# A change to a kernel

A Trainium2 kernel in raw Bass. Each change is traced through the code before it is run; then its result is given, and at the end why.

## The inputs

From the reference program:

~~~python
kernel_name = 'mk_decoder_preln_d1_seqx_r8_1f55f2'
~~~

The reference program's inputs, by name, type and shape:

~~~text
x: float32 [4, 256, 256]
ctx_512: float32 [4, 1601, 64]
L0_attn_wq: float32 [2048, 256]
L0_attn_wk: float32 [512, 256]
L0_attn_wv: float32 [512, 256]
L0_attn_wo: float32 [256, 2048]
L0_xattn_Wq: float32 [256, 256]
L0_xattn_Wkv_expand: float32 [512, 64]
L0_xattn_Wout: float32 [256, 256]
L0_ffn_w_gate: float32 [256, 1024]
L0_ffn_w_up: float32 [256, 1024]
L0_ffn_w_down: float32 [1024, 256]
~~~

## The kernel

This version passes the check below. Parts that the changes do not touch are left out, as marked.

~~~python
from contextlib import ExitStack
import numpy as np
import concourse.bass as bass
from concourse import mybir
ALU = mybir.AluOpType
# ... lines 6 to 11 stand in the diff
KT = D // P
TT = S // P
H, KV, HD = 32, 8, 64
R = H // KV
HALF = HD // 2
WIN = 32
QB = 32
NQB = S // QB
WK = QB + WIN
PAIRS = KV // 2
GROUPS = KV // 4
QG = GROUPS * R
RG = QG + GROUPS
XH, XD, L = 16, 16, 64
HG = XH * XD // P
# ... lines 27 to 32 stand in the diff
EPS = 1e-5
# ... lines 34 to 47 stand in the diff
        n = NEXT_USES.index(name)
        return n % NM, n // NM
    last = isinstance(b, int) and b == B - 1
    n = (LAST_USES if last else USES).index(name)
    before = len([m for m in range(len(NEXT_USES)) if m % NM == n % NM])
    per = len([m for m in range(len(USES)) if m % NM == n % NM])
# ... lines 54 to 57 left out
def build(nc, x, ctxT, wqk, wv, wo, xwq, xwk, xwv, xwo, wgu, wd, trig, masks, ident, rowmask, out):
    es = ExitStack()
    with es:
        def sb(name, shape, dt=F32):
            return es.enter_context(nc.sbuf_tensor(name, shape, dt))
        def sem(name):
            return es.enter_context(nc.semaphore(name))
        wqk_sb = sb("wqk_sb", [P, KT, RG, 2, P])
        wv_sb = sb("wv_sb", [P, KT, KV * HD])
        wo_sb = sb("wo_sb", [P, PAIRS, R, D])
        xwq_sb = sb("xwq_sb", [P, KT, D])
# ... lines 69 to 75 stand in the diff
        mask_f = sb("mask_f", [P, 2 * WK + P])
        ident_sb = sb("ident_sb", [P, P])
# ... lines 78 to 95 stand in the diff
        total = sb("total", [P, ND, 8])
        inv = sb("inv", [P, ND, 8])
        pT = sb("pT", [P, 2, 512])
        ctx_sb = sb("ctx_sb", [L, S])
        k2T = sb("k2T", [P, HG, S])
# ... lines 101 to 110 stand in the diff
        s_ident = sem("s_ident")
        s_trig = sem("s_trig")
        s_masks = sem("s_masks")
# ... lines 114 to 121 stand in the diff
        s_zero = sem("s_zero")
        s_cbf = sem("s_cbf")
# ... lines 124 to 127 left out
        s_var = sem("s_var")
        s_rstd = sem("s_rstd")
# ... lines 130 to 135 stand in the diff
        s_exp = sem("s_exp")
        s_sum = sem("s_sum")
        s_inv = sem("s_inv")
        s_norm = sem("s_norm")
# ... lines 140 to 146 left out
        s_mag = sem("s_mag")
        s_beats = sem("s_beats")
# ... lines 149 to 152 left out
        def bank(name, b):
            k, _ = ring_use(name, b)
            return ps[:, BANK_M + k, :]
        def half_banks(name, b):
            return bank(name, b).rearrange("p (t n) -> p t n", t=2)
        def wait_filled(eng, name, b):
            k, n = ring_use(name, b)
            eng.wait_ge(s_filled[k], n + 1)
# ... lines 161 to 172 stand in the diff
            def load_x(b):
                return x[b].rearrange("(t p) d -> p t d", p=P)
            sp.dma_start(x_ln[:], load_x(0)).then_inc(s_xln, 16)
            sp.dma_start(ident_sb[:], ident).then_inc(s_ident, 16)
            for g in (QG, QG + 1):
                sp.dma_start(wqk_sb[:, :, g], wqk[:, :, g]).then_inc(s_wk, 16)
            sp.dma_start(trig_sb[:], trig).then_inc(s_trig, 16)
            sp.dma_start(wv_sb[:], wv).then_inc(s_wv, 16)
            for g in range(0, QG, 2):
                sp.dma_start(wqk_sb[:, :, g:g + 2], wqk[:, :, g:g + 2]).then_inc(s_wq, 16)
            sp.dma_start(mask_f[:], masks).then_inc(s_masks, 16)
            sp.dma_start(rowmask_sb[:], rowmask).then_inc(s_masks, 16)
            sp.dma_start(xwk_sb[:], xwk).then_inc(s_xw, 16)
            sp.dma_start(xwv_sb[:], xwv).then_inc(s_xw, 16)
            sp.dma_start(ctx_sb[:], ctxT[0]).then_inc(s_ctx, 16)
            sp.dma_start(x_res[:], load_x(0)).then_inc(s_xres, 16)
# ... lines 189 to 201 stand in the diff
                if b + 1 < B:
                    sp.wait_ge(s_out, 16 * (b + 1))
                    sp.dma_start(x_res[:], load_x(b + 1)).then_inc(s_xres, 16)
            sp.wait_ge(s_out, 16 * B)
        @block.tensor
        def _(pe):
            def claim(name, b):
# ... lines 209 to 221 stand in the diff
                claim(name, b)
                o = half_banks(name, b)
                for half in range(2):
                    for k in range(KT):
                        mm = pe.matmul(o[:, half, :], wqk_sb[:, k, g, half, :], xnT[:, 0, k, :],
                                       start=(k == 0), stop=(k == KT - 1))
                mm.then_inc(filled(name, b), 1)
            def v_tile(name, b, t):
                claim(name, b)
                for k in range(KT):
                    mm = pe.matmul(bank(name, b), xnT[:, 0, k, t * P:(t + 1) * P], wv_sb[:, k, :],
                                   start=(k == 0), stop=(k == KT - 1))
                mm.then_inc(filled(name, b), 1)
            def unit_scores(b, i):
# ... lines 236 to 255 left out
                else:
# ... lines 257 to 268 left out
                    mm = pe.matmul(o, q2T[:, h0 // HPT, tile * P:(tile + 1) * P],
                                   k2d[:, h0 // HPT, h0 % HPT:h0 % HPT + n, 0:(tile + 1) * P],
                                   start=False, stop=True, skip_group_check=True)
                mm.then_inc(s_score, 1)
            def unit_transpose(b, i):
                u = UNITS * b + i
                pe.wait_ge(s_norm, u + 1)
                if not (isinstance(b, int) and u < 2):
                    pe.wait_ge(s_pT, u - 1)
                for c in range(4):
                    mm = pe.transpose(ps[:, BANK_PT + i % 2, c * P:(c + 1) * P],
                                      prob[:, i % ND, c * P:(c + 1) * P], ident_sb[:])
                mm.then_inc(s_tr, 1)
            def unit_values(b, i):
                u = UNITS * b + i
                pe.wait_ge(s_pT, u + 1)
# ... lines 285 to 292 stand in the diff
                        pe.wait_ge(s_oT, NQB * b + i)
                    for p in range(PAIRS):
                        mm = pe.matmul(ps[:, BANK_O, p * P:(p + 1) * P], vb[:, i, p, :], pT_i[:, p, :],
                                       start=True, stop=True)
# ... lines 297 to 303 stand in the diff
                    for pair in range(2 - tile):
                        quad = (h0 + 2 * pair) % HPT // 2
                        o = ps[32 * quad:32 * quad + 32, BANK_O, :].rearrange("p (g s) -> p g s", g=HG)
                        n = 0
                        for h in range(2):
                            for kt in range(tile + 1):
                                c = (2 * pair + h) if tile == 0 else 2 * h + kt
                                mm = pe.matmul(o[:, h0 // HPT, tile * P:(tile + 1) * P],
# ... lines 312 to 314 left out
                mm.then_inc(s_av, 1)
            def window_out(b, t):
                if t == 0:
                    claim("wo", b)
                pe.wait_ge(s_oT, NQB * b + NQB // TT * (t + 1))
                n = 0
                for p in range(PAIRS):
                    for r in range(R):
                        mm = pe.matmul(half_banks("wo", b)[:, t, :], qs[:, p, t * P:(t + 1) * P, r],
                                       wo_sb[:, p, r, :], start=(n == 0), stop=(n == H // 2 - 1))
# ... lines 325 to 332 stand in the diff
                                   start=True, stop=True)
                mm.then_inc(filled("xk", b), 1)
                claim("xv", b)
                for t in range(TT):
                    mm = pe.matmul(half_banks("xv", b)[:, t, :], ctx_sb[:, t * P:(t + 1) * P], xwv_sb[:],
                                   start=True, stop=True)
                mm.then_inc(filled("xv", b), 1)
            def cross_q(b):
                claim("xq", b)
                wait_drained(pe, "ln2", b)
                for g in range(HG):
                    for k in range(KT):
                        mm = pe.matmul(half_banks("xq", b)[:, g, :], xwq_sb[:, k, g * P:(g + 1) * P],
                                       xnT[:, 1, k, :], start=(k == 0), stop=(k == KT - 1))
                mm.then_inc(filled("xq", b), 1)
            def cross_out(b):
                claim("out", b)
                pe.wait_ge(s_o2T, b + 1)
                for t in range(TT):
                    for g in range(HG):
                        mm = pe.matmul(half_banks("out", b)[:, t, :], o2T[:, g, t * P:(t + 1) * P],
                                       xwo_sb[:, g, :], start=(g == 0), stop=(g == HG - 1))
                mm.then_inc(filled("out", b), 1)
            def gate_up(b, c, j):
                for w, name in enumerate(("gate", "up")):
# ... lines 358 to 366 stand in the diff
                    claim("down", b)
                for j in range(4):
                    pe.wait_ge(s_kept, 4 * (FC * b + c) + j + 1)
                    for t in range(TT):
                        mm = pe.matmul(half_banks("down", b)[:, t, :], hidden[:, c, j, t * P:(t + 1) * P],
                                       wd_sb[:, c * 4 + j, :], start=(c == 0 and t == 0 and j == 0),
                                       stop=(c == FC - 1 and j == 3), skip_group_check=True)
                if c == FC - 1:
                    mm.then_inc(filled("down", b), 1)
            def batch(b, more):
# ... lines 377 to 386 stand in the diff
                        wait_drained(pe, "ln1", b)
                        rope_group("k0", b, QG)
                    if i == 9:
# ... lines 390 to 407 stand in the diff
                    if LAG_T <= i < XU + LAG_T:
                        unit_transpose(b, NQB + i - LAG_T)
                    if i in X_FILL and more:
# ... lines 411 to 431 stand in the diff
            rope_group("k1", None, QG + 1)
            pe.wait_ge(s_wv, 16)
            v_tile("v0", None, 0)
            v_tile("v1", None, 1)
            pe.wait_ge(s_wq, 16 * (QG // 2))
            for g in range(QG):
                rope_group(f"q{g}", None, g)
            pe.wait_ge(s_cbf, 2)
# ... lines 440 to 452 stand in the diff
                dve.wait_ge(s_stats, n)
                for t in range(TT):
                    ins = dve.bn_aggr(moments[:, which, t, :], stats[:, which, t, :])
                ins.then_inc(s_mom, 1)
                dve.wait_ge(s_mom, n)
# ... lines 458 to 465 stand in the diff
                wait_filled(dve, name, b)
                if n > 2:
                    dve.wait_ge(s_addP, pool_sums(n - 2))
# ... lines 469 to 477 stand in the diff
                cos, sin = rope[:, ring, 0], rope[:, ring, 1]
                if g < QG:
                    G, r = g // R, g % R
                    for up in range(2):
                        rows = slice(64 * up, 64 * up + 64)
                        ins = dve.tensor_tensor(qs[64:128, 2 * G + up, :, r], cos[rows, 1, :], sin[rows, 0, :],
                                                ALU.add)
                else:
                    G = g - QG
                    for i in range(4):
                        rows = slice(32 * i, 32 * i + 32)
                        to = 64 + 32 * (i % 2)
                        ins = dve.tensor_tensor(kd[to:to + 32, 2 * G + i // 2, i % 2, WIN:], cos[rows, 1, :],
                                                sin[rows, 0, :], ALU.add)
                ins.then_inc(s_addV, 1)
            def unit_shape(i):
                return dict(g=8 if i < NQB else (4 if i - NQB < XU0 else 2))
            def unit_max(b, i):
# ... lines 496 to 499 left out
                if i >= NQB:
                    dve.tensor_reduce(mx[:, i % ND, 0:g], src, AX.X, ALU.max, negate=True).then_inc(s_max, 1)
                    return
                dve.tensor_reduce(mx[:, i % ND, 0:g], src, AX.X, ALU.max).then_inc(s_max, 1)
# ... lines 504 to 506 left out
                dve.tensor_tensor(prob[:, i % ND, :].rearrange("p (g k) -> p g k", g=g), src,
                                  mx[:, i % ND, 0:g].unsqueeze(2).broadcast_to([P, g, 512 // g]),
                                  ALU.subtract).then_inc(s_sub, 1)
            def unit_sum(b, i):
# ... lines 511 to 517 left out
                    dve.wait_ge(s_sum, NQB * b + i + 1)
# ... lines 519 to 526 stand in the diff
            def chunk_values(b, c, j):
                wait_filled(dve, f"up{c}{j}", b)
                wait_drained(dve, f"gate{c}{j}", b)
                h = hidden[:, c, 2 * j:2 * j + 2, :]
                dve.tensor_tensor(h, h, half_banks(f"up{c}{j}", b), ALU.mult)\
                   .then_inc(drained(f"up{c}{j}", b), 1)
            def sparsify(b, c):
                n = FC * b + c + 1
                dve.wait_ge(s_mag, n)
                dve.tensor_tensor(beats[:, 0:2, :], mag[:, 0::2, :], mag[:, 1::2, :], ALU.is_ge)
                dve.tensor_tensor(beats[:, 2:4, :], mag[:, 0:2, :], mag[:, 2:4, :], ALU.is_ge)
                dve.tensor_tensor(beats[:, 4, :], mag[:, 0, :], mag[:, 3, :], ALU.is_ge)
                dve.tensor_tensor(beats[:, 5, :], mag[:, 1, :], mag[:, 2, :], ALU.is_ge).then_inc(s_beats, 1)
                dve.wait_ge(s_beats, n)
                b01, b23, b02, b13, b03, b12 = (beats[:, k, :] for k in range(6))
                dve.tensor_tensor(part[:, 0:2, :], beats[:, 2:4, :], beats[:, 4:6, :], ALU.add)
                dve.tensor_tensor(part[:, 2, :], b02, b12, ALU.add)
                dve.tensor_tensor(part[:, 3, :], b13, b03, ALU.add).then_inc(s_part, 1)
                dve.wait_ge(s_part, n)
                dve.tensor_tensor(wins[:, 0, :], part[:, 0, :], b01, ALU.add)
                dve.tensor_tensor(wins[:, 1, :], part[:, 1, :], b01, ALU.subtract)
                dve.tensor_tensor(wins[:, 2, :], b23, part[:, 2, :], ALU.subtract)
                dve.tensor_tensor(wins[:, 3, :], part[:, 3, :], b23, ALU.add).then_inc(s_wins, 1)
                dve.wait_ge(s_wins, n)
                for j, (op, least) in enumerate(((ALU.is_ge, 2.0), (ALU.is_ge, 1.0), (ALU.is_ge, 0.0),
                                                 (ALU.is_le, 1.0))):
                    dve.scalar_tensor_tensor(hidden[:, c, j, :], wins[:, j, :], least, hidden[:, c, j, :],
                                             op, ALU.mult).then_inc(s_kept, 1)
            def add_out(b):
                wait_filled(dve, "down", b)
                dve.tensor_tensor(x_res[:], half_banks("down", b), x_res[:], ALU.add)\
                   .then_inc(drained("down", b), 1)
            def next_group(name, b, g, k):
                n = RG * (b + 1) + k
# ... lines 561 to 574 stand in the diff
                        next_group("k0", b, QG, 1)
                    if i == 10 and more:
                        next_group("k1", b, QG + 1, 2)
                wait_filled(dve, "wo", b)
                dve.wait_ge(s_xres, 16 * (b + 1))
# ... lines 580 to 586 stand in the diff
                for i in range(XU + LAG_V):
                    if i < XU:
                        unit_max(b, NQB + i)
                    if 1 <= i <= XU:
# ... lines 591 to 610 stand in the diff
            layer_norm(x_ln, 0, 1)
# ... lines 612 to 616 left out
            for g in range(GROUPS):
                rope_group(f"k{g}", None, QG + g, g + 1)
                rope_sums(f"k{g}", None, QG + g, g + 1)
# ... lines 620 to 625 stand in the diff
                batch(b, b + 1 < B)
        @block.gpsimd
        def _(pool):
            def inverse_root(which, n):
                pool.wait_ge(s_var, n)
                pool.tensor_tensor(rstd[:, which, :], vareps[:, which, :], power[:], ALU.pow).then_inc(s_rstd, 1)
            def rope_sums(name, b, g, n):
                wait_drained(pool, name, b)
                ring = (n - 1) % 2
                cos, sin = rope[:, ring, 0], rope[:, ring, 1]
                done = pool_sums(n - 1)
                if g < QG:
                    G, r = g // R, g % R
                    for up in range(2):
                        if done + up:
                            pool.wait_ge(s_addP, done + up)
                        rows = slice(64 * up, 64 * up + 64)
                        pool.tensor_tensor(qs[0:64, 2 * G + up, :, r], cos[rows, 0, :], sin[rows, 1, :],
                                           ALU.subtract).then_inc(s_addP, 1)
                else:
                    G = g - QG
                    for i in range(4):
                        if done + i:
                            pool.wait_ge(s_addP, done + i)
                        rows = slice(32 * i, 32 * i + 32)
                        to = 32 * (i % 2)
                        pool.tensor_tensor(kd[to:to + 32, 2 * G + i // 2, i % 2, WIN:], cos[rows, 0, :],
                                           sin[rows, 1, :], ALU.subtract).then_inc(s_addP, 1)
            def unit_norm(b, i):
# ... lines 655 to 658 left out
                pool.tensor_tensor(p, p, inv[:, i % ND, 0:g].unsqueeze(2).broadcast_to([P, g, 512 // g]),
                                   ALU.mult).then_inc(s_norm, 1)
            def next_group(name, b, g, k):
                rope_sums(name, b, g, RG * (b + 1) + k)
            def after_sums(b, k):
                pool.wait_ge(s_addP, pool_sums(RG) * (b + 1) + pool_sums(k))
            def batch(b, more):
                after_sums(b, 0)
                for i in range(NQB):
                    if i == 1 and more:
                        inverse_root(0, 3 * b + 2)
                    unit_norm(b, i)
                if more:
                    pool.wait_ge(s_norm, UNITS * b + NQB)
                    next_group("k0", b, QG, 1)
                    next_group("k1", b, QG + 1, 2)
                    after_sums(b, 2)
                inverse_root(1, 3 * b + (3 if more else 2))
# ... lines 677 to 681 left out
                for i in range(XU + LAG_V):
                    if 1 <= i <= XU:
                        unit_norm(b, NQB + i - 1)
                    if i in X_FILL and more:
                        pool.wait_ge(s_norm, UNITS * b + NQB + min(i, XU))
                        g = X_FILL[i]
                        next_group(f"q{g}", b, g, 3 + g)
                        after_sums(b, 3 + g)
                inverse_root(2, 3 * b + (4 if more else 3))
                if more:
                    pool.wait_ge(s_rstd, 3 * b + 4)
                    for g in range(5, QG):
                        next_group(f"q{g}", b, g, 3 + g)
# ... lines 695 to 697 left out
            pool.memset(vb[:], 0.0).then_inc(s_zero, 1)
# ... lines 699 to 706 left out
        def _(act):
            def copy_norm(name, b, which):
# ... lines 709 to 727 stand in the diff
                    act.wait_ge(s_sub, NQB * b + i + 1)
                    act.activation(prob[:, i % ND, :], prob[:, i % ND, :], ACT.Exp, scale=HD ** -0.5)\
                       .then_inc(s_exp, 1)
                    return
                act.wait_ge(s_max, u + 1)
                act.wait_ge(s_tr, u - ND + 1)
                g = 4 if i - NQB < XU0 else 2
                k = 512 // g
                for h in range(g):
                    ins = act.activation(prob[:, i % ND, h * k:(h + 1) * k],
                                         ps[:, BANK_S + i % 2, h * k:(h + 1) * k], ACT.Exp,
                                         bias=mx[:, i % ND, h:h + 1], accum_out=total[:, i % ND, h:h + 1])
                ins.then_inc(s_exp, 1)
            def unit_pT(b, i):
                u = UNITS * b + i
                act.wait_ge(s_tr, u + 1)
                if not (isinstance(b, int) and u < 2):
                    act.wait_ge(s_av, u - 1)
                act.activation(pT[:, i % 2, :], ps[:, BANK_PT + i % 2, :], ACT.Copy).then_inc(s_pT, 1)
            def unit_out(b, i):
                act.wait_ge(s_av, UNITS * b + i + 1)
                act.activation(qs_rows[:, :, i * P:(i + 1) * P],
# ... lines 750 to 757 stand in the diff
                    for t in range(TT):
                        ins = act.activation(v2z[:, t, e::2, e * XD:(e + 1) * XD], src[:, t, :, e, :], ACT.Copy)
# ... lines 760 to 815 stand in the diff
def constants():
    inv_freq = (1.0 / np.float32(10000.0) ** (np.arange(0, HD, 2, dtype=np.float32) / np.float32(HD)))
    angle = np.arange(S, dtype=np.float32)[:, None] * inv_freq.astype(np.float32)[None, :]
    cos, sin = np.cos(angle).T, np.sin(angle).T
    trig = np.tile(np.stack([cos, sin], axis=1), (4, 1, 1)).astype(np.float32)
    q, k = np.arange(QB)[:, None], np.arange(WK)[None, :]
    hidden = (k > WIN + q) | (k < q)
    first = hidden | (k < WIN)
# ... lines 824 to 827 left out
    return trig, masks, np.eye(P, dtype=np.float32), rowmask
# ... lines 829 to 861 left out
~~~

## The check

Each version is built for the chip and then run in the instruction-level simulator with its race detector on. The run must end, and the outputs must be finite and agree with the reference within bounds. A version can fail by a data race, a semaphore race, a deadlock, NaN or inf, wrong values, a read of memory that it has not written, or a refusal by the build. The simulator fills memory that was never written with NaN and refuses most reads of bytes that still belong to an earlier tile.

## Change 1, to the kernel above

~~~diff
--- before.py
+++ after.py
@@ -6,6 +6,7 @@
 ACT = mybir.ActivationFunctionType
 AX = mybir.AxisListType
 F32 = mybir.dt.float32
+F32R = mybir.dt.float32r
 BF16 = mybir.dt.bfloat16
 P = 128
 B, S, D = 4, 256, 256
@@ -27,6 +28,8 @@
 HPT = P // XD
 XU0, XU1 = 4, 8
 XU = XU0 + XU1
+WCHUNKS = 4
+SPLIT_AT = {3: 0, 4: 1, 8: 2, 9: 3}
 UNITS = NQB + XU
 FF = 1024
 FC = FF // (4 * P)
@@ -34,14 +37,13 @@
 MASKED = -1.0e37
 LAG_T, LAG_V = 3, 4
 ND = 4
-X_FILL = {1: 2, 12: 3, 13: 4}
+X_FILL = {1: 2, 13: 3}
 BANK_S, BANK_PT, BANK_O, BANK_M = 0, 2, 4, 5
 NM = 3
-NEXT_USES = ["ln1", "k0", "k1", "v0", "v1"] + [f"q{g}" for g in range(QG)]
-USES = (["xk", "xv", "ln1", "k0", "wo", "k1", "v0", "v1", "q0", "ln2", "xq", "q1", "q2", "q3", "q4",
-         "out", "q5", "q6", "ln3"]
-        + [f"{w}{c}{j}" for c in range(FC) for j in range(2) for w in ("gate", "up")]
-        + ["q7", "down"])
+NEXT_USES = ["ln1", "k0", "k1", "v0", "v1"] + [f"q{g}" for g in range(QG)] + ["xk", "xv"]
+USES = (["ln1", "k0", "wo", "k1", "v0", "v1", "q0", "q1", "ln2", "xq", "q2", "q3", "q4",
+         "out", "q5", "q6", "ln3", "gate00", "up00", "gate01", "up01", "q7", "gate10", "up10",
+         "gate11", "up11", "down", "xk", "xv"])
 LAST_USES = [u for u in USES if u not in NEXT_USES]
 def ring_use(name, b):
     if b is None:
@@ -69,7 +71,8 @@
         xwk_sb = sb("xwk_sb", [L, D])
         xwv_sb = sb("xwv_sb", [L, D])
         xwo_sb = sb("xwo_sb", [P, HG, D])
-        wgu_sb = sb("wgu_sb", [P, KT, 2, FC * 4, P])
+        wgu_hi = sb("wgu_hi", [P, KT, 2, FC * 4, P], F32R)
+        wgu_lo = sb("wgu_lo", [P, KT, 2, FC * 4, P], F32R)
         wd_sb = sb("wd_sb", [P, FC * 4, D])
         trig_sb = sb("trig_sb", [P, 2, S])
         mask_sb = sb("mask_sb", [P, 2 * WK + P], BF16)
@@ -78,18 +81,23 @@
         ident_bf = sb("ident_bf", [P, P], BF16)
         rowmask_sb = sb("rowmask_sb", [P, HPT])
         power = sb("power", [P, TT])
+        wcols = KT * 2 * FC * 4 * P // WCHUNKS
+        raw = sb("raw", [P, 2, wcols])
         x_ln = sb("x_ln", [P, TT, D])
         x_res = sb("x_res", [P, TT, D])
         stats = sb("stats", [P, 3, TT, 6])
         moments = sb("moments", [P, 3, TT, 2])
         vareps = sb("vareps", [P, 3, TT])
         rstd = sb("rstd", [P, 3, TT])
-        xn = sb("xn", [P, 3, TT, D])
-        xnT = sb("xnT", [P, 3, KT, S])
+        xn = sb("xn", [P, TT, D])
+        xnT = sb("xnT", [P, 2, KT, S])
+        x3_hi = sb("x3_hi", [P, KT, S], F32R)
+        x3_lo = sb("x3_lo", [P, KT, S], F32R)
         rope = sb("rope", [P, 2, 2, 2, S])
         qs = sb("qs", [P, PAIRS, S, R])
         qs_rows = qs[:].rearrange("p c s r -> p c (s r)")
         kd = sb("kd", [P, PAIRS, 2, WIN + S])
+        v_sb = sb("v_sb", [P, TT, KV * HD])
         vb = sb("vb", [P, NQB, PAIRS, 2 * HD])
         prob = sb("prob", [P, ND, 512])
         mx = sb("mx", [P, ND, 8])
@@ -101,10 +109,11 @@
         k2d = sb("k2d", [P, HG, HPT, S])
         v2z = sb("v2z", [P, TT, XH, 2 * XD])
         q2T = sb("q2T", [P, HG, S])
-        o2T = sb("o2T", [P, HG, S])
-        hidden = sb("hidden", [P, FC, 4, S])
-        mag = sb("mag", [P, 4, S])
-        beats = sb("beats", [P, 6, S], BF16)
+        o2T = q2T
+        work = k2d[:].rearrange("p g h s -> p (g h) s")
+        hidden = work[:, 0:4 * FC, :].rearrange("p (c j) s -> p c j s", c=FC)
+        mag = work[:, 4 * FC:4 * FC + 4, :]
+        beats = work[:, 4 * FC + 4:4 * FC + 7, :].bitcast(BF16).rearrange("p a (b s) -> p (a b) s", b=2)
         part = sb("part", [P, 4, S], BF16)
         wins = sb("wins", [P, 4, S], BF16)
         ps = es.enter_context(nc.psum_tensor("ps", [P, 8, 512], F32))
@@ -114,8 +123,8 @@
         s_wk = sem("s_wk")
         s_wq = sem("s_wq")
         s_wv = sem("s_wv")
-        s_wrest = [sem(f"s_w{n}") for n in ("wo", "xattn", "gu", "d")]
-        s_wo, s_xw, s_wgu, s_wd = s_wrest
+        s_wrest = [sem(f"s_w{n}") for n in ("wo", "xattn", "d")]
+        s_wo, s_xw, s_wd = s_wrest
         s_xln = sem("s_xln")
         s_xres = sem("s_xres")
         s_ctx = sem("s_ctx")
@@ -130,6 +139,11 @@
         s_xn = sem("s_xn")
         s_addP = sem("s_addP")
         s_addV = sem("s_addV")
+        s_vb = sem("s_vb")
+        s_x3hi = sem("s_x3hi")
+        s_wraw = [sem(f"s_wraw{k}") for k in range(2)]
+        s_whi = sem("s_whi")
+        s_wlo = sem("s_wlo")
         s_score = sem("s_score")
         s_max = sem("s_max")
         s_sub = sem("s_sub")
@@ -161,12 +175,16 @@
         def wait_drained(eng, name, b):
             k, n = ring_use(name, b)
             eng.wait_ge(s_drained[k], n + 1)
-        def wait_before(eng, name, b):
-            wait_drained(eng, name, b - 1 if not isinstance(b, int) or b else None)
+        def before(b):
+            return b - 1 if not isinstance(b, int) or b else None
         def filled(name, b):
             return s_filled[ring_use(name, b)[0]]
         def drained(name, b):
             return s_drained[ring_use(name, b)[0]]
+        flat = lambda w: w.rearrange("p k w c n -> p (k w c n)")
+        wgu_c = [flat(wgu)[:, c * wcols:(c + 1) * wcols] for c in range(WCHUNKS)]
+        hi_c = [flat(wgu_hi[:])[:, c * wcols:(c + 1) * wcols] for c in range(WCHUNKS)]
+        lo_c = [flat(wgu_lo[:])[:, c * wcols:(c + 1) * wcols] for c in range(WCHUNKS)]
         block = es.enter_context(nc.Block())
         @block.sync
         def _(sp):
@@ -189,13 +207,16 @@
             sp.dma_start(wo_sb[:], wo).then_inc(s_wo, 16)
             sp.dma_start(xwq_sb[:], xwq).then_inc(s_xw, 16)
             sp.dma_start(xwo_sb[:], xwo).then_inc(s_xw, 16)
-            sp.dma_start(wgu_sb[:], wgu).then_inc(s_wgu, 16)
+            for c in range(WCHUNKS):
+                if c >= 2:
+                    sp.wait_ge(s_wlo, c - 1)
+                sp.dma_start(raw[:, c % 2, :], wgu_c[c]).then_inc(s_wraw[c % 2], 16)
             sp.dma_start(wd_sb[:], wd).then_inc(s_wd, 16)
             for b in range(B):
                 if b + 1 < B:
                     sp.wait_ge(s_xn, 3 * b - 1 if b else 1)
                     sp.dma_start(x_ln[:], load_x(b + 1)).then_inc(s_xln, 16)
-                    wait_filled(sp, "xv", b)
+                    wait_filled(sp, "xv", before(b))
                     sp.dma_start(ctx_sb[:], ctxT[b + 1]).then_inc(s_ctx, 16)
                 wait_drained(sp, "down", b)
                 sp.dma_start(out[b].rearrange("(t p) d -> p t d", p=P), x_res[:]).then_inc(s_out, 16)
@@ -209,13 +230,13 @@
                 k, n = ring_use(name, b)
                 if not (isinstance(n, int) and n == 0):
                     pe.wait_ge(s_drained[k], n)
-            def transpose_norm(name, b, which, n):
+            def transpose_norm(name, b, n):
                 claim(name, b)
                 pe.wait_ge(s_xn, n)
                 o = half_banks(name, b)
                 for k in range(KT):
                     for t in range(TT):
-                        mm = pe.transpose(o[:, k, t * P:(t + 1) * P], xn[:, which, t, k * P:(k + 1) * P],
+                        mm = pe.transpose(o[:, k, t * P:(t + 1) * P], xn[:, t, k * P:(k + 1) * P],
                                           ident_sb[:])
                 mm.then_inc(filled(name, b), 1)
             def rope_group(name, b, g):
@@ -285,8 +306,7 @@
                 pT_i = pT[:, i % 2, :].rearrange("p (c n) -> p c n", c=4)
                 if i < NQB:
                     if i == 0:
-                        wait_before(pe, "v0", b)
-                        wait_before(pe, "v1", b)
+                        pe.wait_ge(s_vb, b + 1)
                         if not (isinstance(b, int) and b == 0):
                             pe.wait_ge(s_o2T, b)
                     else:
@@ -297,7 +317,7 @@
                 else:
                     j = i - NQB
                     if j == 0:
-                        wait_drained(pe, "xv", b)
+                        wait_drained(pe, "xv", before(b))
                         pe.wait_ge(s_oT, NQB * (b + 1))
                     tile = 0 if j < XU0 else 1
                     h0 = j * 4 if tile == 0 else (j - XU0) * 2
@@ -325,8 +345,8 @@
                         n += 1
                 if t == TT - 1:
                     mm.then_inc(filled("wo", b), 1)
-            def latent_kv(b):
-                pe.wait_ge(s_ctx, 16 * (b + 1))
+            def latent_kv(b, n):
+                pe.wait_ge(s_ctx, 16 * n)
                 claim("xk", b)
                 for g in range(HG):
                     mm = pe.matmul(half_banks("xk", b)[:, g, :], xwk_sb[:, g * P:(g + 1) * P], ctx_sb[:],
@@ -358,9 +378,12 @@
                     use = f"{name}{c}{j}"
                     claim(use, b)
                     for m in range(2):
-                        for k in range(KT):
-                            mm = pe.matmul(half_banks(use, b)[:, m, :], wgu_sb[:, k, w, c * 4 + 2 * j + m, :],
-                                           xnT[:, 2, k, :], start=(k == 0), stop=(k == KT - 1))
+                        at = c * 4 + 2 * j + m
+                        parts = [(wp[:, k, w, at, :], xp[:, k, :]) for k in range(KT)
+                                 for wp, xp in ((wgu_hi, x3_hi), (wgu_lo, x3_hi), (wgu_hi, x3_lo))]
+                        for n, (wp, xp) in enumerate(parts):
+                            mm = pe.matmul(half_banks(use, b)[:, m, :], wp, xp, start=(n == 0),
+                                           stop=(n == len(parts) - 1))
                     mm.then_inc(filled(use, b), 1)
             def down(b, c):
                 if c == 0:
@@ -377,10 +400,8 @@
                 for i in range(NQB + LAG_V):
                     if i < NQB:
                         unit_scores(b, i)
-                    if i == 1:
-                        latent_kv(b)
-                    if i == 4 and more:
-                        transpose_norm("ln1", b, 0, 3 * b + 2)
+                    if i == 2 and more:
+                        transpose_norm("ln1", b, 3 * b + 2)
                     if LAG_T <= i < NQB + LAG_T:
                         unit_transpose(b, i - LAG_T)
                     if i == 8 and more:
@@ -390,18 +411,17 @@
                         window_out(b, 0)
                     if i == 10 and more:
                         rope_group("k1", b, QG + 1)
-                    if i == 11 and more:
-                        v_tile("v0", b, 0)
                     if i >= LAG_V:
                         unit_values(b, i - LAG_V)
+                if more:
+                    v_tile("v0", b, 0)
                 window_out(b, 1)
                 if more:
                     v_tile("v1", b, 1)
                     rope_group("q0", b, 0)
-                transpose_norm("ln2", b, 1, 3 * b + (3 if more else 2))
+                    rope_group("q1", b, 1)
+                transpose_norm("ln2", b, 3 * b + (3 if more else 2))
                 cross_q(b)
-                if more:
-                    rope_group("q1", b, 1)
                 for i in range(XU + LAG_V):
                     if i < XU:
                         unit_scores(b, NQB + i)
@@ -411,21 +431,28 @@
                         rope_group(f"q{X_FILL[i]}", b, X_FILL[i])
                     if i >= LAG_V:
                         unit_values(b, NQB + i - LAG_V)
+                if more:
+                    rope_group("q4", b, 4)
                 cross_out(b)
                 if more:
                     rope_group("q5", b, 5)
                     rope_group("q6", b, 6)
-                transpose_norm("ln3", b, 2, 3 * b + (4 if more else 3))
+                transpose_norm("ln3", b, 3 * b + (4 if more else 3))
+                if isinstance(b, int) and b == 0:
+                    pe.wait_ge(s_wlo, WCHUNKS)
                 wait_drained(pe, "ln3", b)
-                for c in range(FC):
-                    for j in range(2):
-                        gate_up(b, c, j)
+                for j in range(2):
+                    gate_up(b, 0, j)
                 if more:
                     rope_group("q7", b, 7)
-                for c in range(FC):
-                    down(b, c)
+                for j in range(2):
+                    gate_up(b, 1, j)
+                down(b, 0)
+                if more:
+                    latent_kv(b, b + 2)
+                down(b, 1)
             pe.wait_ge(s_ident, 16)
-            transpose_norm("ln1", None, 0, 1)
+            transpose_norm("ln1", None, 1)
             wait_drained(pe, "ln1", None)
             pe.wait_ge(s_wk, 16 * GROUPS)
             rope_group("k0", None, QG)
@@ -440,13 +467,13 @@
             pe.wait_ge(s_zero, 3)
             pe.wait_ge(s_wo, 16)
             pe.wait_ge(s_xw, 16 * 4)
-            pe.wait_ge(s_wgu, 16)
+            latent_kv(None, 1)
             pe.wait_ge(s_wd, 16)
             for b in range(B):
                 batch(b, b + 1 < B)
         @block.vector
         def _(dve):
-            def layer_norm(src, which, n):
+            def layer_norm(src, which, n, prior=None):
                 for t in range(TT):
                     ins = dve.bn_stats(stats[:, which, t, :], src[:, t, :])
                 ins.then_inc(s_stats, 1)
@@ -458,8 +485,10 @@
                 dve.tensor_scalar(vareps[:, which, :], moments[:, which, :, 1], EPS, None,
                                   ALU.add).then_inc(s_var, 1)
                 dve.wait_ge(s_rstd, n)
+                if prior:
+                    wait_filled(dve, *prior)
                 for t in range(TT):
-                    ins = dve.tensor_scalar(xn[:, which, t, :], src[:, t, :], moments[:, which, t, 0:1],
+                    ins = dve.tensor_scalar(xn[:, t, :], src[:, t, :], moments[:, which, t, 0:1],
                                             rstd[:, which, t:t + 1], ALU.subtract, ALU.mult)
                 ins.then_inc(s_xn, 1)
             def rope_group(name, b, g, n):
@@ -469,9 +498,9 @@
                 src = half_banks(name, b)
                 ring = (n - 1) % 2
                 cos, sin = rope[:, ring, 0], rope[:, ring, 1]
-                dve.tensor_tensor(cos, src, trig_sb[:, 0:1, :].broadcast_to([P, 2, S]), ALU.mult)
-                dve.tensor_tensor(sin, src, trig_sb[:, 1:2, :].broadcast_to([P, 2, S]), ALU.mult)\
-                   .then_inc(drained(name, b), 1)
+                for by, to in enumerate((cos, sin)):
+                    ins = dve.tensor_tensor(to, src, trig_sb[:, by:by + 1, :].broadcast_to([P, 2, S]), ALU.mult)
+                ins.then_inc(drained(name, b), 1)
             def rope_sums(name, b, g, n):
                 wait_drained(dve, name, b)
                 ring = (n - 1) % 2
@@ -519,8 +548,20 @@
                 if not (isinstance(b, int) and u < ND):
                     dve.wait_ge(s_norm, u - ND + 1)
                 dve.reciprocal(inv[:, i % ND, 0:g], total[:, i % ND, 0:g]).then_inc(s_inv, 1)
+            def v_blocks(b, q):
+                if q % (P // QB) == 0:
+                    wait_drained(dve, f"v{q // (P // QB)}", b)
+                rows = slice(q % (P // QB) * QB, q % (P // QB) * QB + QB)
+                src = v_sb[rows, q // (P // QB), :].rearrange("p (c e d) -> p c e d", c=PAIRS, e=2)
+                for e in range(2):
+                    for own in range(2 if q + 1 < NQB else 1):
+                        u = q + own
+                        to = 64 * e + WIN * (1 - own)
+                        ins = dve.tensor_copy(vb[to:to + QB, u, :, e * HD:(e + 1) * HD], src[:, :, e, :])
+                if q == NQB - 1:
+                    ins.then_inc(s_vb, 1)
             def cross_keys(b):
-                wait_drained(dve, "xk", b)
+                wait_drained(dve, "xk", before(b))
                 for h in range(HPT):
                     ins = dve.tensor_scalar(k2d[:, 1, h, :], k2T[:, 1, :], rowmask_sb[:, h:h + 1], None, ALU.mult)
                 ins.then_inc(s_k2v, 1)
@@ -561,14 +602,15 @@
                 rope_group(name, b, g, n)
                 rope_sums(name, b, g, n)
             def batch(b, more):
+                first = isinstance(b, int) and b == 0
                 for i in range(NQB + LAG_V):
                     if i < NQB:
                         unit_max(b, i)
                     if 1 <= i <= NQB:
                         unit_sum(b, i - 1)
-                    if i == 1 and more:
+                    if i == 0 and more:
                         dve.wait_ge(s_xln, 16 * (b + 2))
-                        layer_norm(x_ln, 0, 3 * b + 2)
+                        layer_norm(x_ln, 0, 3 * b + 2, ("ln1", None) if first else ("ln3", b - 1))
                     if i == 5:
                         cross_keys(b)
                     if i == 9 and more:
@@ -580,7 +622,7 @@
                 dve.tensor_tensor(x_res[:], half_banks("wo", b), x_res[:], ALU.add)\
                    .then_inc(drained("wo", b), 1)
                 wait_drained(dve, "wo", b)
-                layer_norm(x_res, 1, 3 * b + (3 if more else 2))
+                layer_norm(x_res, 1, 3 * b + (3 if more else 2), ("ln1", b) if more else ("ln3", b - 1))
                 if more:
                     next_group("q0", b, 0, 3)
                     next_group("q1", b, 1, 4)
@@ -591,20 +633,34 @@
                         unit_sum(b, NQB + i - 1)
                     if i in X_FILL and more:
                         next_group(f"q{X_FILL[i]}", b, X_FILL[i], 3 + X_FILL[i])
+                    if 3 <= i < 3 + NQB and more:
+                        v_blocks(b, i - 3)
+                    if i in SPLIT_AT and first:
+                        c = SPLIT_AT[i]
+                        dve.wait_ge(s_whi, c + 1)
+                        dve.tensor_tensor(lo_c[c], raw[:, c % 2, :], hi_c[c].bitcast(F32), ALU.subtract)\
+                           .then_inc(s_wlo, 1)
+                if more:
+                    next_group("q4", b, 4, 7)
                 wait_filled(dve, "out", b)
                 dve.tensor_tensor(x_res[:], half_banks("out", b), x_res[:], ALU.add)\
                    .then_inc(drained("out", b), 1)
                 wait_drained(dve, "out", b)
-                layer_norm(x_res, 2, 3 * b + (4 if more else 3))
+                layer_norm(x_res, 2, 3 * b + (4 if more else 3), ("ln2", b))
+                dve.wait_ge(s_x3hi, b + 1)
+                dve.tensor_tensor(x3_lo[:], half_banks("ln3", b), x3_hi[:].bitcast(F32), ALU.subtract)\
+                   .then_inc(drained("ln3", b), 1)
                 if more:
                     next_group("q5", b, 5, 8)
                     next_group("q6", b, 6, 9)
-                for c in range(FC):
-                    for j in range(2):
-                        chunk_values(b, c, j)
-                    sparsify(b, c)
+                for j in range(2):
+                    chunk_values(b, 0, j)
                 if more:
                     next_group("q7", b, 7, 10)
+                sparsify(b, 0)
+                for j in range(2):
+                    chunk_values(b, 1, j)
+                sparsify(b, 1)
                 add_out(b)
             dve.memset(power[:], -0.5).then_inc(s_zero, 1)
             dve.wait_ge(s_xln, 16)
@@ -620,6 +676,7 @@
             for g in range(QG):
                 rope_group(f"q{g}", None, g, GROUPS + g + 1)
                 rope_sums(f"q{g}", None, g, GROUPS + g + 1)
+                v_blocks(None, g)
             dve.wait_ge(s_masks, 32)
             dve.tensor_copy(mask_sb[:], mask_f[:]).then_inc(s_cbf, 1)
             for b in range(B):
@@ -709,19 +766,9 @@
                 wait_filled(act, name, b)
                 act.activation(xnT[:, which], half_banks(name, b), ACT.Copy)\
                    .then_inc(drained(name, b), 1)
-            def v_blocks(name, b, t):
+            def v_copy(name, b, t):
                 wait_filled(act, name, b)
-                src = bank(name, b).rearrange("p (c e d) -> p c e d", c=PAIRS, e=2)
-                for q in range(P // QB):
-                    u = P // QB * t + q
-                    for e in range(2):
-                        for own in range(2):
-                            if u + 1 - own >= NQB:
-                                continue
-                            to = 64 * e + WIN * own
-                            ins = act.activation(vb[to:to + QB, u + 1 - own, :, e * HD:(e + 1) * HD],
-                                                 src[q * QB:(q + 1) * QB, :, e, :], ACT.Copy)
-                ins.then_inc(drained(name, b), 1)
+                act.activation(v_sb[:, t, :], bank(name, b), ACT.Copy).then_inc(drained(name, b), 1)
             def unit_exp(b, i):
                 u = UNITS * b + i
                 if i < NQB:
@@ -750,8 +797,7 @@
                                ps[:, BANK_O, :].rearrange("p (c n) -> p c n", c=PAIRS), ACT.Copy).then_inc(s_oT, 1)
             def latent_kv(b):
                 wait_filled(act, "xk", b)
-                act.activation(k2T[:], half_banks("xk", b), ACT.Copy)\
-                   .then_inc(drained("xk", b), 1)
+                act.activation(k2T[:], half_banks("xk", b), ACT.Copy).then_inc(drained("xk", b), 1)
                 wait_filled(act, "xv", b)
                 src = half_banks("xv", b).rearrange("p t (h e d) -> p t h e d", h=XH // 2, e=2)
                 for e in range(2):
@@ -760,56 +806,67 @@
                 ins.then_inc(drained("xv", b), 1)
             def cross_keys(b, h):
                 if h == 0:
-                    wait_drained(act, "xk", b)
+                    wait_drained(act, "xk", before(b))
                 ins = act.activation(k2d[:, 0, h, :], k2T[:, 0, :], ACT.Copy, scale=rowmask_sb[:, h:h + 1])
                 if h == HPT - 1:
                     ins.then_inc(s_k2a, 1)
+            def gate(b, c, j):
+                use = f"gate{c}{j}"
+                wait_filled(act, use, b)
+                act.activation(hidden[:, c, 2 * j:2 * j + 2, :], half_banks(use, b), ACT.Silu)\
+                   .then_inc(drained(use, b), 1)
+            def magnitudes(b, c):
+                wait_drained(act, f"up{c}1", b)
+                if c:
+                    act.wait_ge(s_beats, FC * b + c)
+                act.activation(mag, hidden[:, c], ACT.Abs).then_inc(s_mag, 1)
             def batch(b, more):
                 for i in range(NQB + LAG_V):
-                    if i < NQB:
-                        unit_exp(b, i)
-                    if i == 2:
-                        latent_kv(b)
-                    if i == 4 and more:
-                        copy_norm("ln1", b, 0)
                     if LAG_T <= i < NQB + LAG_T:
                         unit_pT(b, i - LAG_T)
                     if i >= LAG_V:
                         unit_out(b, i - LAG_V)
+                    if i < NQB:
+                        unit_exp(b, i)
+                    if i == 2 and more:
+                        copy_norm("ln1", b, 0)
                     if 3 <= i < 3 + HPT:
                         cross_keys(b, i - 3)
                 if more:
-                    v_blocks("v0", b, 0)
-                    v_blocks("v1", b, 1)
+                    v_copy("v0", b, 0)
+                    v_copy("v1", b, 1)
                 copy_norm("ln2", b, 1)
                 wait_filled(act, "xq", b)
                 act.activation(q2T[:], half_banks("xq", b), ACT.Copy, scale=XD ** -0.5)\
                    .then_inc(drained("xq", b), 1)
                 for i in range(XU + LAG_T):
+                    if i >= LAG_T:
+                        unit_pT(b, NQB + i - LAG_T)
                     if i < XU:
                         unit_exp(b, NQB + i)
-                    if i >= LAG_T:
-                        unit_pT(b, NQB + i - LAG_T)
+                    if i in SPLIT_AT and isinstance(b, int) and b == 0:
+                        c = SPLIT_AT[i]
+                        act.wait_ge(s_wraw[c % 2], 16 * (c // 2 + 1))
+                        act.activation(hi_c[c], raw[:, c % 2, :], ACT.Copy).then_inc(s_whi, 1)
                 act.wait_ge(s_av, UNITS * (b + 1))
                 act.activation(o2T[:], ps[:, BANK_O, :].rearrange("p (g s) -> p g s", g=HG), ACT.Copy)\
                    .then_inc(s_o2T, 1)
-                copy_norm("ln3", b, 2)
-                for c in range(FC):
-                    for j in range(2):
-                        use = f"gate{c}{j}"
-                        wait_filled(act, use, b)
-                        if not (isinstance(b, int) and b == 0):
-                            wait_filled(act, "down", b - 1)
-                        act.activation(hidden[:, c, 2 * j:2 * j + 2, :], half_banks(use, b), ACT.Silu)\
-                   .then_inc(drained(use, b), 1)
-                    wait_drained(act, f"up{c}1", b)
-                    if c or not (isinstance(b, int) and b == 0):
-                        act.wait_ge(s_beats, FC * b + c)
-                    act.activation(mag[:], hidden[:, c], ACT.Abs).then_inc(s_mag, 1)
+                wait_filled(act, "ln3", b)
+                act.activation(x3_hi[:], half_banks("ln3", b), ACT.Copy).then_inc(s_x3hi, 1)
+                for j in range(2):
+                    gate(b, 0, j)
+                magnitudes(b, 0)
+                for j in range(2):
+                    gate(b, 1, j)
+                magnitudes(b, 1)
+                if more:
+                    latent_kv(b)
+                    wait_filled(act, "down", b)
             copy_norm("ln1", None, 0)
+            v_copy("v0", None, 0)
+            v_copy("v1", None, 1)
             act.wait_ge(s_zero, 3)
-            v_blocks("v0", None, 0)
-            v_blocks("v1", None, 1)
+            latent_kv(None)
             act.wait_ge(s_masks, 32)
             for b in range(B):
                 batch(b, b + 1 < B)
~~~

### Trace

1. Hunks in order.
 - Constants: F32R, WCHUNKS=4, SPLIT_AT; X_FILL loses q4; NEXT_USES gains xk, xv at the end; USES is reordered.
 - SBUF: wgu_sb becomes wgu_hi/wgu_lo (F32R) plus raw; xn loses its `which` axis; xnT has 2 slots; x3_hi/x3_lo and v_sb are added; o2T aliases q2T; hidden, mag and beats alias k2d.
 - Semaphores: s_wgu leaves; s_vb, s_x3hi, s_wraw[2], s_whi and s_wlo arrive.
 - sp: four raw chunk loads, and the ctx load gated by `before(b)`.
 - PE: latent_kv moves to the batch end, gate_up uses three products, and orders change.
 - DVE: `prior` wait, v_blocks, x3_lo, weight split.
 - ACT: v_copy, gate, magnitudes, x3_hi, weight hi, pT ahead of exp.

2. Ring counts. NEXT_USES has 5+8+2=15 names, with NM=3. USES: ln1,k0,wo,k1,v0,v1,q0,q1,ln2,xq,q2,q3,q4,out,q5,q6,ln3,gate00,up00,gate01,up01,q7,gate10,up10,gate11,up11,down,xk,xv = 29. PE claim order in batch: ln1 (i=2), k0 (8), wo (9), k1 (10), v0, v1, q0, q1, ln2, xq, q2, q3, q4, out, q5, q6, ln3, gate/up 0, q7, gate/up 1, down, xk, xv. Inside gate_up each j issues gate then up, which matches. `down(b, 0)` claims down at c==0, then latent_kv, then `down(b, 1)`. This matches USES.

3. Prologue order on PE: ln1, k0, k1, v0, v1, q0..q7, then latent_kv(None,1): xk, xv. This matches NEXT_USES. LAST_USES excludes ln1, k0, k1, v*, q*, xk, xv: wo, ln2, xq, out, ln3, the eight gate/up, down = 14. In the last batch PE issues exactly those.

4. Does the down accumulation suffer from xk and xv in between? down index 26, bank 26%3=2; xk 27, bank 0; xv 28, bank 1. Different banks. xk needs the previous use of bank 0 drained: gate11 (index 24), drained by ACT silu; xv needs up11 (25), drained by DVE. Both are released before sparsify(b,1). No cycle.

5. Down across batches: `start=(c == 0 and t == 0 and j == 0)`, unchanged. Its bits clear over the whole bank, and t=1 overwrites. Fine.

6. ctx_sb. Batch b's sp waits `wait_filled(sp, "xv", before(b))` before loading ctxT[b+1]. At b=0, before=None: the prologue xv is filled. PE latent_kv(b, b+2) waits s_ctx 16*(b+2): the load made in iteration b is increment b+2. Good. sp iteration b first waits `s_xn >= 3b-1`, for b=1 this is 2: xn of batch 1's ln1. The x_ln source is read by that norm. Good.
 At b=1 the ctx load waits for xv of batch 0, filled at its end. But s_wraw, s_ctx: outstanding DMAs on s_ctx are serialised by the xv wait.

7. Raw chunk loads on sp precede the batch loop. c=2 waits s_wlo 1, which DVE gives at i=4 of SPLIT_AT... key 3→chunk 0, 4→1, 8→2, 9→3 in the cross loop of batch 0. sp therefore blocks before wd, and before the x_ln load of b=0, until DVE reaches the cross loop i=3 of batch 0. DVE in batch 0 at i=0 with more does `dve.wait_ge(s_xln, 16 * (b + 2))` = 32. The second x_ln load is in sp's batch loop, after all four raw loads. Is that a cycle? sp: raw c=2 waits s_wlo>=1. s_wlo comes from `.then_inc(s_wlo, 1)` under `if i in SPLIT_AT and first` in DVE's cross loop, after the window loop. DVE's window loop at i=0 waits s_xln>=32, of which the prologue supplies 16 and the rest comes from `sp.dma_start(x_ln[:], load_x(b + 1))` inside `for b in range(B)`, after the raw loop on the same in-order queue.

8. Could another queue load x_ln or raise s_xln? The sp lines show the only printed x_ln loads: the prologue `load_x(0)` and the loop's. Gaps left out of the listing (lines 695 to 706, pool/act starts) cannot be seen. Are sp instructions in program order? `wait_ge` on sp holds the sequencer, so later DMAs on it do not issue. The second clue: PE executes `pe.wait_ge(s_wd, 16)` in the prologue, before `for b in range(B)`. wd is also issued after the raw loop: `sp.dma_start(wd_sb[:], wd).then_inc(s_wd, 16)`. So PE cannot enter batch 0 until s_wlo reaches 2, while s_wlo needs DVE's cross loop, which needs unit scores from PE's batch 0.

9. Test the cycle with numbers. sp issues raw 0 and raw 1 (s_wraw[0]=16, s_wraw[1]=16), then waits s_wlo>=1. DVE finishes the prologue, enters batch(0): unit_max(0,0) needs a score from PE (the wait itself is in left-out lines), then waits s_xln>=32 with value 16. PE waits s_wd>=16 with value 0. ACT issues hi_c[0] only in its cross loop at i=3, after unit_exp(0, …) for the window units, which wait on `s_sub`. Nothing raises s_wlo. Both waits, s_wd and s_xln, independently depend on sp passing c=2. This is a closed wait cycle on every schedule.

10. Is the batch loop perhaps rolled, making `first` a different case? `isinstance(b, int) and b == 0` holds in a `range(B)` loop; s_wlo is still incremented only in that loop. No increment of s_wlo elsewhere is printed; its name is introduced by this change, so unchanged left-out lines cannot hold one.

11. Remaining places, briefly. Could the build refuse first? Space: raw is 2×1024×4 = 8 KiB (wcols = 2·2·8·128/4 = 1024); hi and lo add 16 KiB over one copy; x3 adds 4 KiB, v_sb 4 KiB; savings are xn 4, xnT 2, o2T 2, hidden 8, mag 4, beats 3 KiB. Net about +9 KiB against the passing version, whose total cannot be formed from the left-out lines; roughly: wqk 20, wv 4, wo 16, xwq 2, wgu 32, wd 8, qs 16, kd 9, vb 32 reach nowhere near 208 KiB with the rest. 
 Correction: wqk is KT·RG·2·P·4 = 2·10·2·128·4 = 20 KiB, wo is 4·4·256·4 = 16 KiB, vb is 8·4·128·4 = 16 KiB, qs is 4·256·4·4 = 16 KiB; k2d is 2·8·256·4 = 16 KiB, v2z 4 KiB. wgu hi and lo are 16 KiB each. The sum stays below the limit.

12. Operand legality: F32R tiles written by ACT and DVE, matmuls with both operands F32R, and bitcast to F32 for the subtract, all consistent in dtype. The k2d alias needs 4·2+4+3=15 of its 16 rows. v_blocks copies 32-row pieces with one SBUF input. No refusal is visible.

13. Races possible later (hidden over k2d, q2T against o2T, guarded by s_av and drains) lie past the point of stopping. The prologue's earlier accesses, v_copy and v_blocks(None, g), are ordered by drained v0/v1 and s_vb, and `s_zero` for vb sits on lines not fully printed.

14. Weighing: sp holds at `sp.wait_ge(s_wlo, c - 1)` with c=2, PE at `pe.wait_ge(s_wd, 16)`, DVE short of its split. The fault is certain on every schedule and precedes any batch output, so a deadlock is the forecast; the main rival is a build refusal over the rounded operands.

Verdict before the run: it deadlocks (chance of passing: 4 in 100).

### Result

The version deadlocked.

~~~text
DeadlockException: Deadlock detected!
simulate(): machine quiescent with 32 timeline(s) still parked — deadlock:
  core 0 I-184: parked on SemWait { wait: SyncWait { sync_type: semaphore, id: 108, ant_name: Some("s_wd"), wait_mode: sem_ge_imm, wait_value: Some(16), wait_reg: None }, receive_overhead_ns: 12 }
  core 0 I-2551: parked on SemWait { wait: SyncWait { sync_type: semaphore, id: 133, ant_name: Some("s_score"), wait_mode: sem_ge_imm, wait_value: Some(1), wait_reg: None }, receive_overhead_ns: 7 }
  core 0 I-3899: parked on SemWait { wait: SyncWait { sync_type: semaphore, id: 138, ant_name: Some("s_inv"), wait_mode: sem_ge_imm, wait_value: Some(1), wait_reg: None }, receive_overhead_ns: 35 }
[cut]
~~~

## Trying a fix

Steps 7 to 9 found it: `s_wd` 16 is PE's wait behind sp's hold on `s_wlo`. The `s_score` 1 waiter likely follows from it. `s_inv` 1, likely Pool's first `unit_norm`, also exposes DVE's norm moved to `i == 0`. Chunks 2 and 3 must follow wd, x_ln and ctx.

~~~diff
--- before.py
+++ after.py
@@ -208,7 +208,5 @@
             sp.dma_start(xwq_sb[:], xwq).then_inc(s_xw, 16)
             sp.dma_start(xwo_sb[:], xwo).then_inc(s_xw, 16)
-            for c in range(WCHUNKS):
-                if c >= 2:
-                    sp.wait_ge(s_wlo, c - 1)
+            for c in range(2):
                 sp.dma_start(raw[:, c % 2, :], wgu_c[c]).then_inc(s_wraw[c % 2], 16)
             sp.dma_start(wd_sb[:], wd).then_inc(s_wd, 16)
@@ -219,4 +217,8 @@
                     wait_filled(sp, "xv", before(b))
                     sp.dma_start(ctx_sb[:], ctxT[b + 1]).then_inc(s_ctx, 16)
+                if b == 0:
+                    for c in range(2, WCHUNKS):
+                        sp.wait_ge(s_wlo, c - 1)
+                        sp.dma_start(raw[:, c % 2, :], wgu_c[c]).then_inc(s_wraw[c % 2], 16)
                 wait_drained(sp, "down", b)
                 sp.dma_start(out[b].rearrange("(t p) d -> p t d", p=P), x_res[:]).then_inc(s_out, 16)
@@ -674,4 +676,5 @@
                 rope_group(f"k{g}", None, QG + g, g + 1)
                 rope_sums(f"k{g}", None, QG + g, g + 1)
+            dve.wait_ge(s_zero, 3)
             for g in range(QG):
                 rope_group(f"q{g}", None, g, GROUPS + g + 1)
@@ -723,5 +726,5 @@
                 after_sums(b, 0)
                 for i in range(NQB):
-                    if i == 1 and more:
+                    if i == 0 and more:
                         inverse_root(0, 3 * b + 2)
                     unit_norm(b, i)
@@ -748,5 +751,5 @@
                 if more:
                     pool.wait_ge(s_rstd, 3 * b + 4)
-                    for g in range(5, QG):
+                    for g in range(4, QG):
                         next_group(f"q{g}", b, g, 3 + g)
             pool.wait_ge(s_zero, 1)
~~~

The chunk waits now follow every load needed to reach the split. Pool supplies `s_rstd` before `unit_norm(b, 0)` needs DVE's later `s_inv`, and its tail includes q4, which the shortened `X_FILL` dropped. DVE also waits for the zeroing before its new writes to `vb`. The left-out Pool lines and where the third `s_zero` increment stands are the main risks, besides hidden races in the aliases; the printed orders support a likely pass. Chance of passing: 77 in 100.

The patched version passed the check.

The patched version passed the check; it was not run on a chip. Chunks 2 and 3 no longer hold wd or x_ln, so the cycle is cured and the split kept. "must follow wd, x_ln and ctx" is false for ctx: batch 1's is first needed at batch 0's end. `s_inv` 1 "exposes" nothing by itself: it fits sp's stop too. The `s_zero` wait guesses at left-out lines; no hunk ran alone. Pool's q4 could precede `inverse_root(2, ...)`.

## Why change 1 failed

The rule comes from the code: a wait holds what follows on its queue. Before the change, the one `wgu_sb` load had no wait in front of it.

A partner engine's order must agree too: DVE's norm needs `s_rstd` before `unit_sum(b, 0)`, while Pool gave it after `unit_norm(b, 0)`, which needs that sum. The norm at `i == 1` had avoided this.

A chip would hang too: the Trainium skill (Debugging Trainium Hangs) lists unsatisfiable semaphore waits as a cause of hangs.

The trace in hindsight. The forecast was right, and by the real cause. Steps 7 to 9 decided it.

Step 7's "which DVE gives at i=4" is false: s_wlo reaches 1 at i=3, as its own key list says. Step 11's "vb 32" is false: 8·4·128·4 bytes is 16 KiB, as its correction says. Its "nowhere near 208 KiB" is false as well: the printed `sb` lines of the failing version add up to 211,864 bytes per partition, about 207 KiB, so the tensors only just fit. Its claim that the passing version's total "cannot be formed" is false too: every `sb` line is printed, and they add up to 202,648 bytes.

The trace missed both Pool faults, which by the printed orders would have stopped the kernel had sp been fixed alone (not run); the patched version mends both. The wait in `unit_norm` and the body of `pool_sums` stand in left-out lines and are inferred. Step 9's score wait rests partly on left-out lines, which the message supports. Step 14's rival, a build refusal, is settled: the program was built and simulated.

To carry over. When a DMA queue gains a wait on a later phase's compute, list every load behind it and check whether that phase needs one, or whether any engine must wait for one before it can reach that phase, as PE did for `s_wd`. When a norm or rope group moves on one engine, check that its partner engine moved too.
